# A change to a kernel

A Trainium2 kernel in raw Bass. Each change is traced through the code before it is run; then its result is given, and at the end why.

## The inputs

The reference program's inputs, by name, type and shape:

~~~text
x: float32 [4, 512, 512]
ctx_1024: float32 [4, 512, 256]
g_xattn: float32 [1]
g_ffn: float32 [1]
L0_xattn_Wq: float32 [128, 256]
L0_xattn_bq: float32 [128]
L0_xattn_Wk: float32 [128, 256]
L0_xattn_bk: float32 [128]
L0_ffn_router_w: float32 [8, 512]
L0_ffn_shared_gate: float32 [352, 512]
L0_ffn_shared_up: float32 [352, 512]
L0_ffn_shared_down: float32 [512, 352]
L0_ffn_w_gate: float32 [8, 352, 512]
L0_ffn_w_up: float32 [8, 352, 512]
L0_ffn_w_down: float32 [8, 512, 352]
~~~

## The kernel

This version passes the check below. Parts that the changes do not touch are left out, as marked.

~~~python
from contextlib import ExitStack
import concourse.bass as bass
from concourse import mybir
ALU = mybir.AluOpType
ACT = mybir.ActivationFunctionType
AX = mybir.AxisListType
F32 = mybir.dt.float32
F32R = mybir.dt.float32r
BF16 = mybir.dt.bfloat16
U32 = mybir.dt.uint32
P = 128
EPS = 1e-5
TAKEN = 1e30
TOP = 2
def at_least(eng, sem, n):
    if n > 0:
        eng.wait_ge(sem, n)
def gated_block(nc, x, xT, ctxT, small, wqk, sguT, sdT, wguT, wdT, out):
    NB, L, N = x.shape
    C = ctxT.shape[1]
    D = wqk.shape[3]
    E = wguT.shape[0]
    I = sdT.shape[0]
    LT, NT, CT = L // P, N // P, C // P
    KI = [P, P, I - 2 * P]
    IT = len(KI)
    TT = NB * LT
    TOK = TT * P
    ROW = N // 2 + 2
    DST, WT = N // 2, N // 2 + 1
    GU = 2 * I + E
    REG = P + TOK
    NE = (TOK * TOP + (P - 1) * E) // P
    SLOTS = 4
    NQ = (NE + 2) // SLOTS + 1
    last_b = NB - 1
    LATE = 1 << 15
# ... lines 38 to 45 left out
    with ExitStack() as ctx:
        def sb(name, shape, dt=F32):
            return ctx.enter_context(nc.sbuf_tensor(name, shape, dt))
# ... lines 49 to 66 left out
        unused_at = sb("unused_at", [P, NE])
        fill_at = sb("fill_at", [P, TT])
        tile_no = sb("tile_no", [P, SLOTS * NQ])
        tile_row = sb("tile_row", [P, NE])
# ... lines 71 to 81 left out
        rexp_sb = sb("rexp_sb", [P, LT, E + 1])
        mask = [sb(f"mask{i}", [P, LT, E]) for i in range(TOP)]
        picked = sb("picked", [P, LT, E])
        rv = [sb(f"rv{i}", [P, LT]) for i in range(3)]
        rank_of = sb("rank_of", [P, TOP, LT])
        second = sb("second", [P, TOP, LT])
        token = sb("token", [P, TT])
        tot = sb("tot", [P, E, LT])
# ... lines 90 to 102 stand in the diff
        erow = sb("erow", [P, NE], U32)
        padr = sb("padr", [P, ROW], U32)
        again = sb("again", [P, NE], U32)
# ... lines 106 to 116 stand in the diff
        KP = NT // 2
        wgu_lo = sb("wgu_lo", [P, KP, E, 2 * I], BF16)
        top = -(-nc.sbuf_base // 32) * 32
        def place(items, start):
            made = []
            for name, shape, dt in items:
                start = -(-start // 32) * 32
                made.append(nc.alloc_sbuf_tensor_at(name, shape, dt, offset=start))
                n = 1
                for d in shape[1:]:
                    n *= d
                start += n * (2 if dt == BF16 else 4)
            assert start <= nc.sbuf_usable_end, (start, nc.sbuf_usable_end)
            return made, start
        rows_at = top
        lnb, logits_at = place(((f"lnb{c}", [P, LT, ROW], U32) for c in range(TOP)), rows_at)
        (lgT,), top = place((("lgT", [P, L], F32),), logits_at)
        (lnT_hi, lnT_lo), lnT_end = place((
            ("lnT_hi", [P, NT, L], F32R), ("lnT_lo", [P, NT, L], F32R)), top)
        (hT_hi, hT_lo), hT_end = place((
            ("hT_hi", [P, IT, L], F32R), ("hT_lo", [P, IT, L], F32R)), lnT_end)
        (sig,), sig_end = place((("sig", [P, 2, L], F32),), hT_end)
        (cx1,), cx1_end = place((("cx1", [P, CT, L], F32),), hT_end)
        assert cx1_end <= sig_end
        (sgu_hi, sgu_lo, sd_hi, sd_lo), att = place((
            ("sgu_hi", [P, NT, GU], F32R), ("sgu_lo", [P, NT, GU], F32R),
            ("sd_hi", [P, IT, N], F32R), ("sd_lo", [P, IT, N], F32R)), sig_end)
        (xT_raw, cx, wqk_sb, q_hi, q_lo, k_hi, k_lo, prob, xT_hi, xT_lo, probT_hi, probT_lo, lnr2), _end = place((
# ... lines 145 to 147 left out
            ("probT_hi", [P, NT, L], F32R), ("probT_lo", [P, NT, L], F32R), ("lnr2", [P, LT, N], F32)), att)
        (sgu_raw,), _ = place((("sgu_raw", [P, NT, GU], F32),), top)
        (sd_raw,), _ = place((("sd_raw", [P, IT, N], F32),), lnT_end)
        held = _end - LT * N * 4
        (wgu_hi, wd_sb), w_end = place((
            ("wgu_hi", [P, NT - KP, E, 2 * I], BF16), ("wd_sb", [P, IT, E, N], BF16)), att)
        assert w_end <= held - 2 * NT * L * 4
        early_end = att + (NT - KP) * E * 2 * I * 2
        assert early_end <= att + (2 * NT * L + CT * L + CT * 2 * D + 4 * L) * 4
        (za,), za_end = place((("za", [P, TT, N], BF16),), top)
        assert za_end <= lnT_end
        (zb,), zb_end = place((("zb", [P, TT, N], BF16),), att)
        assert zb_end <= w_end
        (xt, xTb, hrow), x_end = place((
            ("xt", [P, SLOTS, ROW], U32), ("xTb", [P, 2, NT, P], BF16), ("hrow", [P, 2, IT * P], BF16)), held)
        assert x_end <= _end
        (ysb,), ysb_end = place((("ysb", [P, SLOTS, N], BF16),), rows_at)
        assert ysb_end <= logits_at
        (hTb,), hTb_end = place((("hTb", [P, 2, IT, P], BF16),), logits_at)
# ... lines 167 to 179 stand in the diff
            return wgu_lo[:, k, e, lo:lo + n] if k < KP else wgu_hi[:, k - KP, e, lo:lo + n]
        s = {n: sem(n) for n in (
            "ctx_in ctx0a_in ctx0b_in ctx1_in w_in small_in sgu_in sd_in wgu_in wgu2_in wd_in const gates split_hi split_lo "
            "stat1 rstd1 stat2 var2 rstd2 coef ln2 proj qhi qlo t2 lnThi lnTlo xThi xTlo probT probTlo eng nmax expd rden prb tp "
            "xmm x1 base lgcopy lgT lgshift rexp pick order weight rank place placed scat scat_end all_rows late rowsb rowsb2 sgate sup sigd hid hhi hlo dm shared "
            "sent packed xT_in padrows padout tabs cxt xev cgu csig ch ct cev cy yev dchain pchain hot zsum comb outd").split()}
        s_xl = [sem(f"xt_in{i}") for i in range(SLOTS)]
        s_yd = [sem(f"y_out{i}") for i in range(SLOTS)]
        s_za = [sem(f"za_in{b}") for b in range(NB)]
        s_zb = [sem(f"zb_in{i}") for i in range(TT // 2)]
        X_IN = [sem(f"x_in{b}") for b in range(NB)]
# ... lines 191 to 209 left out
            return bank[{last_b: 5, last_b - 1: 0}.get(b, 6)]
        QK_BANK = 0
        def energy_bank(b, j):
            if b == last_b:
                return bank[j % 2]
            return bank[((4, 5, 6, 7), (2, 3, 4, 5), (2, 3, 0, 1))[b][j]]
        def ln2_bank(b, j):
# ... lines 217 to 223 stand in the diff
            def load_x(b):
                sp.dma_start(acc[:, LT * b:LT * (b + 1), :], x[b].rearrange("(j p) n -> p j n", p=P)).then_inc(X_IN[b], 16)
            def load_ctx(b):
                dst, done = (cx1, "ctx1_in") if b == 1 else (cx, "ctx_in")
                sp.dma_start(dst[:], ctxT[b].rearrange("(k p) l -> p k l", p=P)).then_inc(s[done], 16)
            def load_xT(b):
                sp.dma_start(xT_raw[:], xT[b].rearrange("(k p) l -> p k l", p=P)).then_inc(s["xT_in"], 16)
            sp.dma_start(wqk_sb[:], wqk).then_inc(s["w_in"], 16)
            for k, done in enumerate(("ctx0a_in", "ctx0b_in")):
                sp.dma_start(cx[:, k, :], ctxT[0, k * P:(k + 1) * P, :]).then_inc(s[done], 16)
# ... lines 234 to 236 left out
            sp.dma_start(sgu_raw[:], sguT.rearrange("(k p) i -> p k i", p=P)).then_inc(s["sgu_in"], 16)
            for k in range(IT):
                sp.dma_start(sd_raw[0:KI[k], k, :], sdT[k * P:k * P + KI[k], :]).then_inc(s["sd_in"], 16)
            sp.wait_ge(s["proj"], 2)
            load_ctx(2)
            sp.wait_ge(s["padrows"], 1)
            for e in range(E + 1):
                sp.dma_start(xg[e * REG:e * REG + P, :], padr[:]).then_inc(s["padout"], 16)
            for b in range(1, NB):
                if b == 2:
                    sp.wait_ge(s["proj"], 6)
                    load_ctx(3)
                sp.wait_ge(s["xThi"], b)
                sp.wait_ge(s["xTlo"], b)
                load_xT(b)
# ... lines 252 to 257 stand in the diff
                if free is not None:
                    sp.wait_ge(s["xev"], free)
                row = sp.value_load(erow[0:1, u:u + 1], min_val=0, max_val=E * REG)
                sp.dma_start(xt[:, slot_, :], xg[bass.ds(row, P), :]).then_inc(s_xl[slot_], 16)
            for r in range(SLOTS):
                both = sp.value_load(late_i[0:1, r:r + 1], min_val=LATE, max_val=3 * LATE - 1)
                sp.wait_ge(s["all_rows"], both // LATE)
# ... lines 265 to 270 stand in the diff
            sp.wait_ge(s["sent"], 1)
            sent = [sp.value_load(sent_i[0:1, r:r + 1], min_val=16, max_val=16 * len(range(r, NE, SLOTS))) for r in range(SLOTS)]
            for r in range(SLOTS):
                sp.wait_ge(s_yd[r], sent[r])
            def load_za(b):
# ... lines 276 to 282 stand in the diff
                sp.wait_ge(s_yd[r], 16 * len(range(r, NE, SLOTS)))
            for i in range(0, TT, 2):
                sp.dma_start(zb[:, i:i + 2], zt[1, :, i:i + 2]).then_inc(s_zb[i // 2], 16)
            for t in range(TT):
                if t < LT * last_b:
                    sp.wait_ge(s["comb"], t + 1)
                else:
                    sp.wait_ge(s["shared"], t + 1)
                sp.dma_start(out[t * P:(t + 1) * P, :], acc[:, t, :]).then_inc(s["outd"], 16)
            sp.wait_ge(s["outd"], 16 * TT)
        @block.gpsimd
        def _(pool):
            nc.gpsimd.memset(ones[:], 1.0).then_inc(s["const"], 1)
            nc.gpsimd.memset(half[:], -0.5).then_inc(s["const"], 1)
            pool.wait_ge(s["const"], 2)
            nc.gpsimd.affine_select(out=ident[:], in_=ones[:], compare_op=ALU.is_equal, fill=0.0, base=0,
                                    pattern=[[-1, P]], channel_multiplier=1).then_inc(s["const"], 1)
            nc.gpsimd.affine_select(out=tri[:], in_=ones[:], compare_op=ALU.is_gt, fill=0.0, base=0,
                                    pattern=[[1, P]], channel_multiplier=-1).then_inc(s["const"], 1)
            pool.wait_ge(s["const"], 4)
            nc.gpsimd.tensor_copy(identb[:], ident[:]).then_inc(s["const"], 1)
            def iota(t, pattern, base, mult=0):
                nc.gpsimd.iota(t, pattern, base=base, channel_multiplier=mult,
                               allow_small_or_imprecise_dtypes=True).then_inc(s["const"], 1)
            iota(down_idx[:], [[0, LT], [-1, E]], E)
            iota(region0[:], [[REG, E]], P)
            iota(filled[:], [[REG, E + 1]], P)
            nc.gpsimd.memset(less_mean[:], -1.0 / N).then_inc(s["const"], 1)
            iota(part[:], [[0, 1]], 0, 1)
            for i in range(2 * SLOTS - 1):
                nc.gpsimd.memset(powers[:, i:i + 1], float(E ** i)).then_inc(s["const"], 1)
            iota(token[:], [[P, TT]], 0, 1)
            iota(unused_at[:], [[P, NE]], TOP * TOK, 1)
# ... lines 316 to 321 stand in the diff
            nc.gpsimd.memset(padr[:], 0).then_inc(s["padrows"], 1)
            nc.gpsimd.memset(mark[:], 0.0).then_inc(s["all_rows"], 1)
            chain = [0]
            def link(ins):
                chain[0] += 1
                ins.then_inc(s["pchain"], 1)
                pool.wait_ge(s["pchain"], chain[0])
            def gate(c):
                return tg[:, c:c + 1].to_broadcast([P, LT])
            def factor1(b):
                pool.wait_ge(s["stat1"], LT * (b + 1))
                link(nc.gpsimd.tensor_scalar(ve[0][:], mv[0][:, :, 1], EPS, None, ALU.add))
                link(nc.gpsimd.tensor_tensor(rs[0][:], ve[0][:], half[:], ALU.pow))
                nc.gpsimd.tensor_tensor(rs[0][:], rs[0][:], gate(0), ALU.mult).then_inc(s["rstd1"], 1)
            def factors2(b):
# ... lines 337 to 341 left out
                link(nc.gpsimd.tensor_tensor(grow[:], rs[1][:], gate(1), ALU.mult))
                link(nc.gpsimd.tensor_tensor(grow[:], grow[:], ones[:, 0:LT], ALU.add))
                link(nc.gpsimd.tensor_tensor(drop[:], rs[1][:], gate(2), ALU.mult))
                nc.gpsimd.tensor_tensor(drop[:], drop[:], mv[1][:, :, 0], ALU.mult).then_inc(s["coef"], 1)
            def x_low(b):
                pool.wait_ge(s["xThi"], b + 1)
                at_least(pool, s["xmm"], LT * b)
                nc.gpsimd.tensor_tensor(xT_lo[:], xT_raw[:], xT_hi[:].bitcast(F32), ALU.subtract).then_inc(s["xTlo"], 1)
# ... lines 350 to 355 left out
            nc.gpsimd.tensor_tensor(sgu_lo[:], sgu_raw[:], sgu_hi[:].bitcast(F32), ALU.subtract).then_inc(s["split_lo"], 1)
            for k in range(KP):
                pool.dma_start(wgu_lo[:, k], wguT[:, k * P:(k + 1) * P, :].rearrange("e p i -> p e i")).then_inc(s["wgu_in"], 16)
            def down_low():
                for k in range(IT):
                    pool.wait_ge(s["split_hi"], 2 + k)
                    nc.gpsimd.tensor_tensor(sd_lo[0:KI[k], k, :], sd_raw[0:KI[k], k, :], sd_hi[0:KI[k], k, :].bitcast(F32),
                                            ALU.subtract).then_inc(s["split_lo"], 1)
            def hidden_low(b, c):
                n = IT * b + c
                m = KI[ORDER[c]]
                pool.wait_ge(s["hhi"], n + 1)
                nc.gpsimd.tensor_tensor(hT_lo[0:m, ORDER[c], :], sig[0:m, n % 2, :], hT_hi[0:m, ORDER[c], :].bitcast(F32),
# ... lines 369 to 377 stand in the diff
                        out=xg, out_offset=bass.IndirectOffsetOnAxis(ap=slot[:, c, j:j + 1], axis=0),
                        in_=lnb[c][:, j, :], in_offset=None).then_inc(s["scat" if b < last_b else "scat_end"], 16)
            def rows_copy(b):
                pool.wait_ge(s["ln2"], LT * (b + 1))
                if b:
                    pool.wait_ge(s["scat"], 16 * TOP * LT * b)
                nc.gpsimd.tensor_copy(lnb_rows[0], lnr2[:]).then_inc(s["rowsb"], 1)
            for b in range(last_b - 1):
                factors2(b)
                if b:
                    factor1(b + 1)
                rows_copy(b)
                if b == 0:
# ... lines 391 to 397 stand in the diff
                hidden_low(b, 0)
                hidden_low(b, 1)
                scatter(b, 0)
                hidden_low(b, 2)
                scatter(b, 1)
            b = last_b - 1
# ... lines 404 to 407 left out
            pool.wait_ge(s["xTlo"], NB)
# ... lines 409 to 421 left out
            pool.wait_ge(s["scat_end"], 16 * TOP * LT)
            nc.gpsimd.memset(mark[:], 0.0).then_inc(s["all_rows"], 1)
            def send(u, r):
                pool.wait_ge(s["yev"], u + 1)
                nc.gpsimd.indirect_dma_start(
                    out=z, out_offset=bass.IndirectOffsetOnAxis(ap=dest[:, u:u + 1], axis=0),
# ... lines 428 to 431 left out
        def _(pe):
# ... lines 433 to 477 left out
            def mix(b, rows=range(LT)):
                pe.wait_ge(s["probTlo"], LT * (b + 1))
                pe.wait_ge(s["xTlo"], b + 1)
                for j in rows:
                    if j >= 2:
                        pe.wait_ge(s["x1"], LT * b + j - 1)
                    elif b == last_b:
                        pe.wait_ge(s["shared"], LT * (b - 2) + j + 3)
                    elif b:
                        pe.wait_ge(s["place"], b)
# ... lines 488 to 501 left out
            def turn_logits(b):
# ... lines 503 to 507 left out
                elif b:
                    pe.wait_ge(s["shared"], LT * b)
# ... lines 510 to 535 left out
            def wide_free(b, c, half_):
                n = IT * b + c
                if b == last_b and c == 2:
                    pe.wait_ge(*((s["xev"], NE) if half_ == 0 else (s["cev"], NE)))
# ... lines 540 to 545 left out
                elif b == last_b - 1 and c == 1:
                    pe.wait_ge(s["place"], b + 1)
# ... lines 548 to 553 left out
            def down(b, j, parts=range(IT)):
# ... lines 555 to 557 left out
                if parts[0] == 0:
                    if b == last_b:
                        pe.wait_ge(*((s["yev"], NE) if j < 2 else (s["ch"], NE)))
                    elif j >= 2:
                        pe.wait_ge(s["shared"], LT * b + j - 1)
# ... lines 563 to 590 left out
            pe.wait_ge(s["const"], CONSTS)
# ... lines 592 to 679 left out
            def rows_in(u, r, q):
                pe.wait_ge(s_xl[r], 16 * (q + 1))
                at_least(pe, s["xev"], u)
                for k in range(NT):
                    mm = pe.transpose(bankXT[:, k * P:(k + 1) * P], xtb[:, r, k * P:(k + 1) * P], identb[:])
                mm.then_inc(s["cxt"], 1)
            def wide(u, v, e):
                pe.wait_ge(s["xev"], u + 1)
                at_least(pe, s["ch"], u - 1)
                for half_ in range(2):
                    for k in range(NT):
                        mm = pe.matmul(bank[2 * v + half_][:, 0:I], xTb[:, v, k, :], wgu(k, bass.ds(e, 1), half_ * I, I),
                                       start=(k == 0), stop=(k == NT - 1))
                mm.then_inc(s["cgu"], 1)
            def turn_hidden(u, v):
                pe.wait_ge(s["ch"], u + 1)
                at_least(pe, s["cev"], u)
                for k in range(IT):
# ... lines 698 to 705 stand in the diff
                    mm = pe.matmul(bank[6 + v][:, :], hTb[0:KI[k], v, k, :], wd_sb[0:KI[k], k, bass.ds(e, 1), :],
                                   start=(k == 0), stop=(k == IT - 1))
                mm.then_inc(s["cy"], 1)
            def step(q, r, ids):
# ... lines 710 to 716 stand in the diff
                if u < NE:
                    wide(u, r % 2, ids[r + SLOTS - 1])
            pe.wait_ge(s["lgshift"], 2 * NB)
            pe.wait_ge(s["place"], NB)
            rows_in(0, 0, 0)
            down(b, LT - 1)
            pe.wait_ge(s["hid"], IT * last_b + 2)
# ... lines 724 to 727 left out
            ids = experts(0)
            for u in range(NE + 3):
                q, r = divmod(u, SLOTS)
                if r == SLOTS - 1 and u + 1 < NE + 3:
                    coming = experts(q + 1)
                step(q, r, ids)
                if r == SLOTS - 1:
                    ids = coming
            def routed(t):
                pe.wait_ge(s_za[t // LT], 16)
                pe.wait_ge(s_zb[t // 2], 16)
                at_least(pe, s["comb"], t - len(Z_BANK) + 1)
                if t == 2:
                    pe.wait_ge(s["sigd"], IT * NB)
                if t == 3:
                    pe.wait_ge(s["hid"], IT * NB)
# ... lines 744 to 773 left out
        def _(act):
# ... lines 775 to 795 left out
            def rows_again(b):
                act.wait_ge(s["ln2"], LT * (b + 1))
                at_least(act, s["scat"], 16 * TOP * LT * b)
                act.copy(lnb_rows[1], lnr2[:]).then_inc(s["rowsb2"], 1)
# ... lines 800 to 841 left out
            act.wait_ge(s["const"], CONSTS)
# ... lines 843 to 860 left out
            def choice_exp(b):
                act.wait_ge(s["lgshift"], 2 * (b + 1))
                at_least(act, s["weight"], b)
                act.activation(rexp_sb[:], shifted[:], ACT.Exp).then_inc(s["rexp"], 1)
# ... lines 865 to 944 left out
            def sigmoid(u, v):
                act.wait_ge(s["cgu"], u + 1)
                at_least(act, s["ch"], u - 1)
                act.activation(sigc[:, v, :], bank[2 * v][:, 0:I], ACT.Sigmoid).then_inc(s["csig"], 1)
# ... lines 949 to 952 left out
            def step(q, r):
                u = SLOTS * q + r
                if 1 <= u <= NE:
                    sigmoid(u - 1, (r - 1) % 2)
                if 2 <= u <= NE + 1:
                    hidden_out(u - 2, r % 2)
# ... lines 959 to 963 left out
        def _(dve):
            V = nc.vector
            chain = [0]
            def link(ins):
                chain[0] += 1
                ins.then_inc(s["dchain"], 1)
                dve.wait_ge(s["dchain"], chain[0])
# ... lines 971 to 973 left out
            def variance(b):
                dve.wait_ge(s["stat2"], LT * (b + 1))
                V.tensor_scalar(ve[1][:], mv[1][:, :, 1], EPS, None, ALU.add).then_inc(s["var2"], 1)
# ... lines 977 to 979 left out
            def qk_low(b):
                for n, (dst, hi, bias) in enumerate(((q_lo, q_hi, bq_sb), (k_lo, k_hi, bk_sb))):
                    dve.wait_ge(s["qhi"], 2 * b + n + 1)
                    V.scalar_tensor_tensor(out=dst[:], in0=bank[QK_BANK + n][:, :], scalar=bias, in1=hi[:].bitcast(F32),
                                           op0=ALU.add, op1=ALU.subtract).then_inc(s["qlo"], 1)
            def row_max(b, j):
                dve.wait_ge(s["eng"], LT * b + j + 1)
                V.tensor_reduce(nmx[:, j:j + 1], energy_bank(b, j)[:, :], AX.X, ALU.max, negate=True).then_inc(s["nmax"], 1)
            def over_sum(b, j):
                dve.wait_ge(s["expd"], LT * b + j + 1)
                at_least(dve, s["prb"], LT * b)
                V.reciprocal(rden[:, j:j + 1], den[:, j:j + 1]).then_inc(s["rden"], 1)
            def centred(j):
                dve.wait_ge(s["rden"], j + 1)
                dve.wait_ge(s["prb"], j)
                V.tensor_scalar(prob[:, j, :], energy_bank(0, j)[:, :], rden[:, j:j + 1], -1.0 / N, ALU.mult, ALU.add).then_inc(s["prb"], 1)
            def residual(b, rows=range(LT)):
# ... lines 997 to 1000 left out
                for j in rows:
                    t = LT * b + j
                    dve.wait_ge(s["xmm"], t + 1)
                    V.scalar_tensor_tensor(out=acc[:, t, :], in0=bank[6 + j % 2][:, :], scalar=rs[0][:, j:j + 1],
                                           in1=acc[:, t, :], op0=ALU.mult, op1=ALU.add).then_inc(s["x1"], 1)
# ... lines 1006 to 1009 left out
            def ln2_apply(b):
# ... lines 1011 to 1018 left out
                for j in range(LT):
                    t = LT * b + j
                    V.tensor_scalar(lnr2[:, j, :], acc[:, t, :], mv[1][:, j, 0:1], rs[1][:, j:j + 1],
                                    ALU.subtract, ALU.mult).then_inc(s["ln2"], 1)
            def low(dst, hi, src, b, done_hi, done_lo, j):
                tok = slice(j * P, (j + 1) * P)
                dve.wait_ge(s[done_hi], LT * b + j + 1)
                V.tensor_tensor(dst[:, :, tok], src[:, :].rearrange("p (k l) -> p k l", k=NT),
                                hi[:, :, tok].bitcast(F32), ALU.subtract).then_inc(s[done_lo], 1)
# ... lines 1028 to 1030 left out
            def ln2_low(b, j):
                if b < last_b:
                    at_least(dve, s["sup"], IT * b)
# ... lines 1034 to 1036 left out
            def over_e(v):
                return v.rearrange("p (j a) -> p j a", a=1).to_broadcast([P, v.shape[1], E])
            def choose(b):
                lg = logit_bank(b)[:, 0:LT * E].rearrange("p (j e) -> p j e", e=E)
                dve.wait_ge(s["lgT"], b + 1)
                at_least(dve, s["order"], TOP * b)
                for c in range(TOP):
                    among = lg if c == 0 else ra[1][:]
                    link(V.tensor_reduce(rv[c][:], among, AX.X, ALU.max))
                    link(V.tensor_tensor(ra[2][:], among, over_e(rv[c][:]), ALU.is_equal))
                    link(V.tensor_tensor(ra[2][:], ra[2][:], down_idx[:], ALU.mult))
                    link(V.tensor_reduce(rank_of[:, c, :], ra[2][:], AX.X, ALU.max))
                    link(V.tensor_tensor(mask[c][:], down_idx[:], over_e(rank_of[:, c, :]), ALU.is_equal))
                    if c == 0:
                        link(V.scalar_tensor_tensor(out=ra[1][:], in0=mask[c][:], scalar=-TAKEN, in1=lg,
                                                    op0=ALU.mult, op1=ALU.add))
                V.tensor_tensor(picked[:], mask[0][:], mask[1][:], ALU.add).then_inc(s["pick"], 1)
                V.tensor_tensor(shifted[:, :, 0:E], lg, over_e(rv[0][:]), ALU.subtract).then_inc(s["lgshift"], 1)
                V.tensor_tensor(shifted[:, :, E], rv[1][:], rv[0][:], ALU.subtract).then_inc(s["lgshift"], 1)
                if b:
                    dve.wait_ge(s["scat"], 16 * TOP * LT * b)
                for c in range(TOP):
# ... lines 1059 to 1069 stand in the diff
                link(V.tensor_copy(tot[:], totals))
                flat = lambda v: v[:].rearrange("p e j -> p (e j)")
                link(V.tensor_tensor_scan(flat(upto), flat(reset), flat(tot), 0.0, ALU.mult, ALU.add))
                link(V.tensor_tensor(before[:], upto[:], tot[:], ALU.subtract))
                link(V.tensor_tensor(before[:], before[:],
                                     filled[:, 0:E].rearrange("p (e a) -> p e a", a=1).to_broadcast([P, E, LT]), ALU.add))
                link(V.tensor_tensor(filled[:, 0:E], filled[:, 0:E], upto[:, :, LT - 1], ALU.add))
# ... lines 1077 to 1100 stand in the diff
                link(V.tensor_scalar(limit[:], limit[:], filled[:, 0:1], -float(P), ALU.add, ALU.add))
            def tables_rows():
                link(V.tensor_tensor(big2[:], start, across(skip), ALU.mult))
# ... lines 1104 to 1125 stand in the diff
                mine = powers[:].rearrange("p (a i) -> p a i", a=1)
                V.tensor_tensor(digits[:, :, 0:SLOTS - 1], steps[:, 0:NQ, 1:SLOTS],
                                mine[:, :, 0:SLOTS - 1].to_broadcast([P, NQ, SLOTS - 1]), ALU.mult)
                link(V.tensor_tensor(digits[:, :, SLOTS - 1:], steps[:, 1:NQ + 1, :],
                                     mine[:, :, SLOTS - 1:].to_broadcast([P, NQ, SLOTS]), ALU.mult))
                link(V.tensor_reduce(epack[:], digits[:], AX.X, ALU.add))
                V.tensor_copy(epack_i[:], epack[:]).then_inc(s["packed"], 1)
            def tables_sent():
                link(V.tensor_scalar(slot_rows[:], tile_no[:].rearrange("p (q r) -> p r q", r=SLOTS), tend[:, E - 2:E - 1], None, ALU.is_lt))
                link(V.tensor_reduce(slot_sum[:], slot_rows[:], AX.X, ALU.add))
                V.tensor_scalar(sent_i[:], slot_sum[:], 1.0, 16.0, ALU.max, ALU.mult).then_inc(s["sent"], 1)
            def shared_hidden(b, c):
                n = IT * b + c
                m = KI[ORDER[c]]
                dve.wait_ge(s["sigd"], n + 1)
                dve.wait_ge(s["sup"], sup_at(b, c))
                V.tensor_tensor(sig[0:m, n % 2, :], sig[0:m, n % 2, :], up_bank(b, c)[0:m, :], ALU.mult).then_inc(s["hid"], 1)
            def hidden_low(b, c):
# ... lines 1144 to 1147 left out
                V.tensor_tensor(hT_lo[0:m, k, :], sig[0:m, n % 2, :], hT_hi[0:m, k, :].bitcast(F32),
                                ALU.subtract).then_inc(s["hlo"], 1)
            def shared_out(b, j):
                t = LT * b + j
                dve.wait_ge(s["dm"], t + 1)
                dve.wait_ge(s["base"], t + 1)
                V.scalar_tensor_tensor(out=acc[:, t, :], in0=down_bank(b, j)[:, :], scalar=tg[:, 1:2],
                                       in1=acc[:, t, :], op0=ALU.mult, op1=ALU.add).then_inc(s["shared"], 1)
            V.memset(hot, 0.0).then_inc(s["hot"], 1)
            dve.wait_ge(s["small_in"], 16)
            for n, (dst, hi, bias) in ((1, (k_lo, k_hi, bk_sb)), (0, (q_lo, q_hi, bq_sb))):
                dve.wait_ge(s["qhi"], 2 - n)
                V.scalar_tensor_tensor(out=dst[:], in0=bank[QK_BANK + n][:, :], scalar=bias, in1=hi[:].bitcast(F32),
                                       op0=ALU.add, op1=ALU.subtract).then_inc(s["qlo"], 1)
# ... lines 1162 to 1171 left out
            dve.wait_ge(s["const"], CONSTS)
# ... lines 1173 to 1230 left out
            shared_out(b - 1, 1)
            ln2_low(b, 2)
            ln2_low(b, 3)
            shared_out(b - 1, 2)
            prob_low(last_b, 0)
            prob_low(last_b, 1)
            shared_out(b - 1, 3)
# ... lines 1238 to 1244 left out
            shared_hidden(b, 0)
# ... lines 1246 to 1250 left out
            ln2_low(last_b, 1)
            shared_hidden(b, 1)
            ln2_low(last_b, 2)
            ln2_low(last_b, 3)
            hidden_low(b, 1)
            choose(last_b)
            shared_hidden(b, 2)
# ... lines 1258 to 1282 stand in the diff
                dve.wait_ge(s["csig"], u + 1)
                at_least(dve, s["ct"], u - 1)
                V.tensor_tensor(hrow[:, v, 0:I], sigc[:, v, :], bank[2 * v + 1][:, 0:I], ALU.mult).then_inc(s["ch"], 1)
# ... lines 1286 to 1293 stand in the diff
                u = SLOTS * q + r
                if 1 <= u <= NE:
                    hidden(u - 1, (r - 1) % 2)
                if 3 <= u:
# ... lines 1298 to 1310 stand in the diff
                V.scalar_tensor_tensor(out=acc[:, t, :], in0=bank[Z_BANK[t % len(Z_BANK)]][:, :], scalar=tg[:, 1:2],
                                       in1=acc[:, t, :], op0=ALU.mult, op1=ALU.add).then_inc(s["comb"], 1)
            shared_hidden(last_b, 2)
            hidden_low(last_b, 2)
            for t in range(LT * last_b):
                add_routed(t)
            for j in range(LT):
                shared_out(last_b, j)
# ... lines 1319 to 1342 left out
~~~

## The check

Each version is built for the chip and then run in the instruction-level simulator with its race detector on. The run must end, and the outputs must be finite and agree with the reference within bounds. A version can fail by a data race, a semaphore race, a deadlock, NaN or inf, wrong values, a read of memory that it has not written, or a refusal by the build. The simulator fills memory that was never written with NaN and refuses most reads of bytes that still belong to an earlier tile.

## Change 1, to the kernel above

~~~diff
--- before.py
+++ after.py
@@ -90,13 +90,10 @@
         upto = sb("upto", [P, E, LT])
         before = sb("before", [P, E, LT])
         filled = sb("filled", [P, E + 1])
-        cwg = sb("cwg", [P, TOP, LT])
         slot = sb("slot", [P, TOP, LT], U32)
         cnt = sb("cnt", [P, E])
         ntile = sb("ntile", [P, E])
         tend = sb("tend", [P, E])
-        skip = sb("skip", [P, E])
-        ahead = sb("ahead", [P, E])
         etab = sb("etab", [P, SLOTS * (NQ + 1)])
         powers = sb("powers", [P, 2 * SLOTS - 1])
         epack_i = sb("epack_i", [P, NQ], U32)
@@ -106,11 +103,10 @@
         sent_i = sb("sent_i", [P, SLOTS], U32)
         dest = sb("dest", [P, NE], U32)
         wt = sb("wt", [P, NE], U32)
-        late_in = sb("late_in", [P, E - 1])
-        late_of = sb("late_of", [P, SLOTS, E - 1])
-        late = sb("late", [P, SLOTS])
+        look = sb("look", [P, 3, E])
+        ahead, skip, late_by = look[:, 0, :], look[:, 1, :], look[:, 2, :]
         late_i = sb("late_i", [P, SLOTS], U32)
-        first = sb("first", [P, SLOTS])
+        tile_row_late = sb("tile_row_late", [P, SLOTS])
         mark = sb("mark", [P, 1])
         warm = sb("warm", [P, 1])
         acc = sb("acc", [P, TT, N])
@@ -167,13 +163,16 @@
         assert hTb_end <= top
         (sigc,), sigc_end = place((("sigc", [P, 2, I], F32),), lnT_end - LT * N * 2)
         assert sigc_end <= lnT_end
-        (epack, slot_rows, slot_sum, tf, digits, big, big2, limit, over), big_end = place((
+        (begun, looked, found, first_row, first_lim, first_over, late, first_of, epack, slot_rows, slot_sum, tf, digits, big, big2, limit, over), big_end = place((
+            ("begun", [P, SLOTS, E], F32), ("looked", [P, 3, SLOTS, E], F32), ("found", [P, 3, SLOTS], F32),
+            ("first_row", [P, SLOTS], F32), ("first_lim", [P, SLOTS], F32), ("first_over", [P, SLOTS], F32),
+            ("late", [P, SLOTS], F32), ("first_of", [P, SLOTS], F32),
             ("epack", [P, NQ], F32), ("slot_rows", [P, SLOTS, NQ], F32), ("slot_sum", [P, SLOTS], F32),
             ("tf", [P, NE], F32),
             ("digits", [P, NQ, 2 * SLOTS - 1], F32),
             ("big", [P, max(NE, TT), E], F32), ("big2", [P, NE, E], F32), ("limit", [P, NE], F32), ("over", [P, NE], F32)),
-            held + SLOTS * ROW * 4)
-        assert big_end <= _end
+            top)
+        assert big_end <= lnT_end - LT * N * 2
         xtb = xt[:].rearrange("p s r -> p (s r)").bitcast(BF16).rearrange("p (s r) -> p s r", s=SLOTS)
         lnb_rows = [v[:].rearrange("p j r -> p (j r)").bitcast(BF16).rearrange("p (j r) -> p j r", j=LT)[:, :, 0:N] for v in lnb]
         def wgu(k, e, lo, n):
@@ -217,7 +216,7 @@
             return bank[(6, 7, 2, 3)[j]] if b == 0 else turn_bank(False, j)
         turn_bank = lambda first, j: bank[2 + j if first else 4 + j % 2]
         hot = wgu_lo[:, 0, 0, 0:512]
-        CONSTS = 18 + 2 * SLOTS - 1
+        CONSTS = 20 + 2 * SLOTS - 1
         block = ctx.enter_context(nc.Block())
         @block.sync
         def _(sp):
@@ -252,6 +251,8 @@
                 load_x(b)
             sp.wait_ge(s["padout"], 16 * (E + 1))
             sp.wait_ge(s["scat"], 16 * TOP * LT * last_b)
+            sp.wait_ge(s["rowsb"], NB)
+            sp.wait_ge(s["rowsb2"], NB)
             sp.wait_ge(s["late"], 1)
             sp.wait_ge(s["t2"], TT)
             def load_tile(u, slot_, free):
@@ -265,6 +266,7 @@
                 row = nc.s_assert_within(both % LATE, 0, E * REG, skip_runtime_bounds_check_because="a row of xg by the table")
                 sp.dma_start(xt[:, r, :], xg[bass.ds(row, P), :]).then_inc(s_xl[r], 16)
             sp.wait_ge(s["all_rows"], 2)
+            sp.wait_ge(s["tabs"], 1)
             for u in range(SLOTS, NE):
                 load_tile(u, u % SLOTS, u - SLOTS + 1)
             zt = z[0:TOP * TOK, :].rearrange("(c t p) n -> c p t n", c=TOP, p=P)
@@ -276,7 +278,7 @@
                 sp.dma_start(za[:, LT * b:LT * (b + 1)], zt[0, :, LT * b:LT * (b + 1)]).then_inc(s_za[b], 16)
             for b in range(last_b):
                 load_za(b)
-            sp.wait_ge(s["ch"], NE)
+            sp.wait_ge(s["cgu"], NE)
             load_za(last_b)
             sp.wait_ge(s["cy"], NE)
             for r in range(SLOTS):
@@ -316,6 +318,8 @@
             iota(fill_at[:], [[P, TT]], 0)
             iota(tile_no[:], [[1, SLOTS * NQ]], 0)
             iota(tile_row[:], [[P, NE]], P)
+            iota(tile_row_late[:], [[P, SLOTS]], P + LATE)
+            nc.gpsimd.memset(look[:, 2, E - 1:E], 0.0).then_inc(s["const"], 1)
             nc.gpsimd.memset(etab[:], 0.0).then_inc(s["const"], 1)
             nc.gpsimd.memset(reset[:, :, 1:LT], 1.0).then_inc(s["const"], 1)
             nc.gpsimd.memset(reset[:, :, 0:1], 0.0).then_inc(s["const"], 1)
@@ -369,9 +373,8 @@
                                         ALU.subtract).then_inc(s["hlo"], 1)
             def scatter(b, c):
                 pool.wait_ge(s["order"], TOP * (b + 1))
-                pool.wait_ge(s["placed"], b + 1)
+                pool.wait_ge(s["placed"], TOP * b + c + 1)
                 pool.wait_ge(s["weight"], b + 1)
-                link(nc.gpsimd.tensor_copy(lnb[c][:].bitcast(F32)[:, :, WT], cwg[:, c, :]))
                 pool.wait_ge(s[("rowsb", "rowsb2")[c]], b + 1)
                 for j in range(LT):
                     nc.gpsimd.indirect_dma_start(
@@ -391,7 +394,7 @@
                     down_low()
                     pool.wait_ge(s["padout"], 16 * (E + 1))
                 if b == 0:
-                    pool.wait_ge(s["placed"], 1)
+                    pool.wait_ge(s["placed"], TOP)
                 x_low(b + 1)
                 if b == 0:
                     factor1(1)
@@ -698,8 +701,8 @@
                     mm = pe.transpose(bankHT[:, k * P:(k + 1) * P], hrow[:, v, k * P:(k + 1) * P], identb[:])
                 mm.then_inc(s["ct"], 1)
             def narrow(u, v, e):
-                if u == 0:
-                    pe.wait_ge(s["shared"], LT * last_b)
+                if u < 2:
+                    pe.wait_ge(s["shared"], LT * last_b - 1 + u)
                 pe.wait_ge(s["cev"], u + 1)
                 at_least(pe, s["yev"], u - 1)
                 for k in range(IT):
@@ -710,7 +713,12 @@
                 u = SLOTS * q + r
                 if 2 <= u <= NE + 1:
                     turn_hidden(u - 2, r % 2)
-                if u >= 3:
+                if u in (2, 3):
+                    wide(u, r % 2, ids[r + SLOTS - 1])
+                    narrow(u - 2, r % 2, ids[r + 1])
+                    rows_in(u + 1, (r + 1) % SLOTS, q + 1 if r == SLOTS - 1 else q)
+                    return
+                if u >= 5:
                     narrow(u - 3, (r - 3) % 2, ids[r])
                 if u + 1 < NE:
                     rows_in(u + 1, (r + 1) % SLOTS, q + 1 if r == SLOTS - 1 else q)
@@ -1059,11 +1067,12 @@
                     link(V.tensor_tensor(second[:, c, :], rank_of[:, c, :], rank_of[:, 1 - c, :], ALU.is_lt))
                     V.scalar_tensor_tensor(out=lnb[c][:, :, DST], in0=second[:, c, :], scalar=float(TOK),
                                            in1=token[:, LT * b:LT * (b + 1)], op0=ALU.mult, op1=ALU.add).then_inc(s["order"], 1)
+            weight_at = [v[:].bitcast(F32)[:, :, WT] for v in lnb]
             def weights(b):
                 dve.wait_ge(s["rexp"], b + 1)
                 link(V.tensor_reduce(rv[0][:], rexp_sb[:, :, 0:E], AX.X, ALU.add))
-                link(V.reciprocal(cwg[:, 0, :], rv[0][:]))
-                V.tensor_tensor(cwg[:, 1, :], cwg[:, 0, :], rexp_sb[:, :, E], ALU.mult).then_inc(s["weight"], 1)
+                link(V.reciprocal(weight_at[0], rv[0][:]))
+                V.tensor_tensor(weight_at[1], weight_at[0], rexp_sb[:, :, E], ALU.mult).then_inc(s["weight"], 1)
             def places(b):
                 dve.wait_ge(s["rank"], b + 1)
                 totals = rank_bank(b)[:, LT * E:2 * LT * E].rearrange("p (j e) -> p e j", e=E)
@@ -1077,24 +1086,37 @@
                 V.tensor_tensor(ra[0][:], rank_bank(b)[:, 0:LT * E].rearrange("p (j e) -> p j e", e=E),
                                 before[:].rearrange("p e j -> p j e"), ALU.add).then_inc(s["place"], 1)
                 dve.wait_ge(s["place"], b + 1)
+                at_least(dve, s["scat"], 16 * TOP * LT * b)
                 for c in range(TOP):
                     link(V.tensor_tensor(ra[2][:], mask[c][:], ra[0][:], ALU.mult))
                     link(V.tensor_reduce(rv[c][:], ra[2][:], AX.X, ALU.add))
-                at_least(dve, s["scat"], 16 * TOP * LT * b)
-                link(V.tensor_copy(slot[:, 0, :], rv[0][:]))
-                V.tensor_copy(slot[:, 1, :], rv[1][:]).then_inc(s["placed"], 1)
-            across = lambda v: v[:].rearrange("p (a e) -> p a e", a=1).to_broadcast([P, NE, E])
+                    V.tensor_copy(slot[:, c, :], rv[c][:]).then_inc(s["placed"], 1)
+            across = lambda v, n=NE: v.rearrange("p (a e) -> p a e", a=1).to_broadcast([P, n, E])
             start = big[:, 0:NE]
             def tables_tiles():
                 link(V.tensor_tensor(cnt[:], filled[:, 0:E], region0[:], ALU.subtract))
-                link(V.tensor_tensor(ahead[:], filled[:, 1:E + 1], filled[:, 0:E], ALU.subtract))
+                link(V.tensor_tensor(ahead, filled[:, 1:E + 1], filled[:, 0:E], ALU.subtract))
                 parts = big[:].rearrange("p t e -> p (t e)")[:, 0:E * TT].rearrange("p (e j) -> p e j", e=E)
                 link(V.tensor_tensor(parts, cnt[:].rearrange("p (e a) -> p e a", a=1).to_broadcast([P, E, TT]),
                                      fill_at[:].rearrange("p (a j) -> p a j", a=1).to_broadcast([P, E, TT]), ALU.is_gt))
                 link(V.tensor_reduce(ntile[:], parts, AX.X, ALU.add))
                 link(V.tensor_tensor_scan(tend[:], ones[:, 0:E], ntile[:], 0.0, ALU.mult, ALU.add))
-                link(V.tensor_scalar(skip[:], ntile[:], -float(P), float(REG), ALU.mult, ALU.add))
-                link(V.tensor_tensor(start, over_e(tile_no[:, 0:NE]), across(tend), ALU.is_ge))
+                link(V.tensor_scalar(skip, ntile[:], -float(P), float(REG), ALU.mult, ALU.add))
+            def tables_first():
+                added = upto[:, :, LT - 1]
+                link(V.tensor_tensor(late_by[:, 0:E - 1], added[:, 1:E], added[:, 0:E - 1], ALU.subtract))
+                link(V.tensor_tensor(begun[:], over_e(tile_no[:, 0:SLOTS]), across(tend[:], SLOTS), ALU.is_ge))
+                link(V.tensor_tensor(looked[:], begun[:].rearrange("p (a t) e -> p a t e", a=1).to_broadcast([P, 3, SLOTS, E]),
+                                     look[:].rearrange("p c (a e) -> p c a e", a=1).to_broadcast([P, 3, SLOTS, E]), ALU.mult))
+                link(V.tensor_reduce(found[:], looked[:], AX.X, ALU.add))
+                link(V.tensor_tensor(first_row[:], found[:, 1, :], tile_row_late[:], ALU.add))
+                link(V.tensor_scalar(first_lim[:], found[:, 0, :], filled[:, 0:1], float(LATE - P), ALU.add, ALU.add))
+                link(V.tensor_tensor(first_over[:], first_row[:], first_lim[:], ALU.subtract))
+                link(V.scalar_tensor_tensor(out=late[:], in0=first_over[:], scalar=0.0, in1=found[:, 2, :], op0=ALU.min, op1=ALU.add))
+                link(V.tensor_scalar(late[:], late[:], added[:, 0:1], 0.0, ALU.add, ALU.is_gt))
+                link(V.tensor_tensor(first_of[:], first_row[:], first_lim[:], ALU.min))
+                V.scalar_tensor_tensor(out=late_i[:], in0=late[:], scalar=float(LATE), in1=first_of[:],
+                                       op0=ALU.mult, op1=ALU.add).then_inc(s["late"], 1)
             def tables_limits():
                 link(V.tensor_tensor(big2[:], start, across(ahead), ALU.mult))
                 link(V.tensor_reduce(limit[:], big2[:], AX.X, ALU.add))
@@ -1104,22 +1126,12 @@
                 link(V.tensor_reduce(tf[:], big2[:], AX.X, ALU.add))
                 link(V.tensor_tensor(tf[:], tf[:], tile_row[:], ALU.add))
                 V.tensor_tensor(erow[:], tf[:], limit[:], ALU.min).then_inc(s["tabs"], 1)
-            def tables_late():
-                added = upto[:, :, LT - 1]
+            def tables_again():
                 link(V.tensor_tensor(over[:], tf[:], limit[:], ALU.subtract))
-                link(V.tensor_tensor(first[:], tf[:, 0:SLOTS], limit[:, 0:SLOTS], ALU.min))
-                link(V.tensor_tensor(late_in[:], added[:, 1:E], added[:, 0:E - 1], ALU.subtract))
-                link(V.tensor_tensor(late_of[:], start[:, 0:SLOTS, 0:E - 1],
-                                     late_in[:].rearrange("p (a e) -> p a e", a=1).to_broadcast([P, SLOTS, E - 1]), ALU.mult))
-                link(V.tensor_reduce(late[:], late_of[:], AX.X, ALU.add))
-                link(V.scalar_tensor_tensor(out=late[:], in0=over[:, 0:SLOTS], scalar=0.0, in1=late[:], op0=ALU.min, op1=ALU.add))
-                link(V.tensor_scalar(late[:], late[:], added[:, 0:1], 0.0, ALU.add, ALU.is_gt))
-                link(V.scalar_tensor_tensor(out=late[:], in0=late[:], scalar=float(LATE), in1=first[:], op0=ALU.mult, op1=ALU.add))
-                V.tensor_scalar(late_i[:], late[:], float(LATE), None, ALU.add).then_inc(s["late"], 1)
-            def tables_again():
                 link(V.scalar_tensor_tensor(out=again[:], in0=over[:], scalar=part[:], in1=unused_at[:],
                                             op0=ALU.is_gt, op1=ALU.mult))
             def tables_experts():
+                link(V.tensor_tensor(start, over_e(tile_no[:, 0:NE]), across(tend[:]), ALU.is_ge))
                 link(V.tensor_reduce(tf[:], start, AX.X, ALU.add))
                 link(V.tensor_scalar(etab[:, SLOTS:SLOTS + NE], tf[:], float(E - 1), None, ALU.min))
                 steps = etab[:].rearrange("p (q r) -> p q r", r=SLOTS)
@@ -1258,25 +1270,13 @@
             weights(last_b)
             places(last_b)
             hidden_low(b, 2)
-            dve.wait_ge(s["rowsb"], NB)
-            dve.wait_ge(s["rowsb2"], NB)
-            tables_tiles()
-            tables_limits()
-            tables_rows()
-            tables_late()
-            shared_out(b, 0)
-            shared_hidden(last_b, 0)
-            shared_out(b, 1)
-            shared_hidden(last_b, 1)
-            tables_again()
-            shared_out(b, 2)
-            tables_experts()
-            tables_sent()
-            link(V.memset(hrow[:, :, I:IT * P], 0.0))
             def rows_out(u, r):
                 dve.wait_ge(s["cxt"], u + 1)
                 at_least(dve, s["cgu"], u - 1)
-                V.tensor_tensor(dest[:, u:u + 1], xt[:, r, DST:DST + 1], again[:, u:u + 1], ALU.max)
+                if u < 3:
+                    V.tensor_copy(dest[:, u:u + 1], xt[:, r, DST:DST + 1])
+                else:
+                    V.tensor_tensor(dest[:, u:u + 1], xt[:, r, DST:DST + 1], again[:, u:u + 1], ALU.max)
                 V.tensor_copy(wt[:, u:u + 1], xt[:, r, WT:WT + 1])
                 V.tensor_copy(xTb[:, r % 2], bankXT[:, 0:N].rearrange("p (k l) -> p k l", k=NT)).then_inc(s["xev"], 1)
             def hidden(u, v):
@@ -1286,8 +1286,6 @@
             def result(u, v, slot_, q):
                 dve.wait_ge(s["cy"], u + 1)
                 at_least(dve, s_yd[slot_], 16 * q)
-                if u == 0:
-                    dve.wait_ge(s["all_rows"], 2)
                 V.tensor_scalar(ysb[:, slot_, :], bank[6 + v][:, :], wt[:, u:u + 1].bitcast(F32), None,
                                 ALU.mult).then_inc(s["yev"], 1)
             def step(q, r):
@@ -1298,13 +1296,33 @@
                     result(u - 3, (r - 3) % 2, (r - 3) % SLOTS, q if r == 3 else q - 1)
                 if u + 1 < NE:
                     rows_out(u + 1, (r + 1) % SLOTS)
+            tables_tiles()
+            tables_first()
+            shared_out(b, 0)
+            tables_experts()
+            shared_hidden(last_b, 0)
+            shared_out(b, 1)
+            shared_hidden(last_b, 1)
+            dve.wait_ge(s["rowsb"], NB)
+            dve.wait_ge(s["rowsb2"], NB)
+            link(V.memset(hrow[:, :, I:IT * P], 0.0))
             rows_out(0, 0)
+            tables_limits()
+            rows_out(1, 1)
+            shared_out(b, 2)
+            rows_out(2, 2)
+            hidden(0, 0)
+            tables_rows()
+            hidden(1, 1)
             shared_out(b, 3)
-            step(0, 0)
+            tables_again()
+            V.tensor_tensor(dest[:, 0:3], dest[:, 0:3], again[:, 0:3], ALU.max)
+            rows_out(3, 3)
+            tables_sent()
+            for u in range(3, NE + 3):
+                step(u // SLOTS, u % SLOTS)
             hidden_low(last_b, 0)
             hidden_low(last_b, 1)
-            for u in range(1, NE + 3):
-                step(u // SLOTS, u % SLOTS)
             def add_routed(t):
                 dve.wait_ge(s["zsum"], t + 1)
                 dve.wait_ge(s["base"], t + 1)
~~~

### Trace

1. The diff, hunk by hunk.
- `cwg`, `skip`, `ahead`, `late_in`, `late_of`, `first` go; `look` [P,3,E] and `tile_row_late` come.
- Table scratch gains eight buffers and moves from `held + SLOTS*ROW*4` to `top`.
- `CONSTS` 18 to 20 (plus 7). Sync gains waits on `rowsb`, `rowsb2`, `tabs`; before `load_za(last_b)` the wait on `ch` becomes `cgu`.
- Pool: two more constants; `scatter` loses its weight copy and waits `placed` per choice.
- PE: `narrow` waits `shared` 11 and 12; `step` reordered at u = 2, 3.
- DVE: weights go straight to `lnb`, `slot` is written per choice, `tables_first` replaces `tables_late`, the tail is reordered, and `all_rows` 2 leaves `result`.

2. Constants. The additions are `iota(tile_row_late...)`, one increment, and `memset(look[:, 2, E-1:E])`, one increment. 18 + 2 = 20. Column E-1 of `late_by` is thus written before DVE's CONSTS wait passes; `tables_first` writes columns 0..E-2. All of `look` is defined before `looked` reads it: `ahead` and `skip` come from `tables_tiles`.

3. Values in `tables_first`. Row is found[1] + P + LATE + P*t; limit is found[0] + filled[0] + LATE - P. Their difference loses LATE, so it equals the old `over`. The minimum carries one LATE, and `late*LATE` adds another, so `both // LATE` is 1 or 2 as before, and `both % LATE` is the row. Values stay below 3*32768, exact in fp32.

4. Weights and places. `weight_at[c]` is column WT of `lnb[c]`, outside the bf16 columns 0:N filled by the row copies. `choose(b)` has already waited on `scat` for 16*TOP*LT*b, so the previous scatters have read it. The write of choice 1 reads choice 0 after a `link`. `placed` goes 1, 2, 3, 4; `scatter(b,c)` wants 2b+c+1, and `x_low` after batch 0 wants 2. These match.

5. Scratch at `top`. Does PE still read `lnT_hi` for the last batch? `ln2_low` waits for `sup` only if `b < last_b`, and `assert w_end <= held - 2 * NT * L * 4` reserves the probT place; this suggests the last batch's copy lies there, though its deciding lines are left out. Batch 2's hidden work (`shared_hidden(b, 2)`) waits on `sup` before the tables. `za` lands on the scratch too, but `load_za` waits on `sent`, issued after `tables_again`. The end is held below `sigc` by an assert.

6. `xt`, `xTb`, `hrow` lie over `lnr2`. Sync now waits for both row copies before loading `xt`; DVE waits for both before the `hrow` memset and `rows_out(0,0)`. Moving the tables ahead of these waits is harmless, since scratch is no longer there.

7. PE order. u=0: rows_in(1), wide(0). u=1: rows_in(2), wide(1). u=2: turn_hidden(0), wide(2), narrow(0), rows_in(3). u=3: turn_hidden(1), wide(3), narrow(1), rows_in(4). u=4: turn_hidden(2), rows_in(5), wide(4). u=5: turn_hidden(3), narrow(2). Each tile appears once. Expert digits: tile t of q=0 is ids[3+t]; narrow(0) takes ids[r+1] = ids[3], narrow(1) ids[4]. Right.

8. Deadlock? DVE `rows_out(0)` needs cxt 1, which PE issues before `down(b, 3)`; that wants shared 10, given by `shared_out(b,1)`, earlier on DVE. PE wants hid 11, given before `rows_out(0)`. `rows_out(2)` wants cgu 1, which needs `packed`, already given. wide(2) wants xev 3 and ch 1; wide(3) wants xev 4 and ch 2. narrow(0) wants shared 11, from `shared_out(b,2)` before `rows_out(2)`. narrow(1) wants 12, before `rows_out(3)`. `rows_out(3)` needs cxt 4, after narrow(0), and cgu 2. No cycle. Whether bank 6 is free at shared 11 depends on `down_bank`, which is left out.

9. `dest`. Tiles 0..2 are copied raw, then maxed with `again` after `tables_again`'s linked write. Links on later DVE instructions in the FIFO cover the copies. `send(0)` waits yev 1, which comes from step(0,3), later than the max. Closed.

10. The removed `all_rows` wait. `ysb` lies at `rows_at`, on `lnb`, from which the last scatters read. `result(0)` now follows `rows_out(3)`, which follows the load of tile 3, for which sync waits on `all_rows` >= 1 or 2 depending on `late_i`. If any of the first four tiles is late, the order holds; otherwise `result(0)` can overwrite scatter sources. Tile 4's unconditional wait for 2 comes too late, because `result(0)` precedes `rows_out(4)` in step(0,3). This depends on the routing: with roughly four tiles per expert, tile 3 would usually hold last-batch rows. A possible race, not a certain one.

11. The changed za wait. `sigc` is placed at `lnT_end - LT*N*2`. `za` starts at `top` and is TT*N*2 = 16*N*2 = 32N bytes with LT = 4, L = 512; lnT is 2*NT*L*4 = 32N bytes. So `za[:, 12:16]`, the target of `load_za(last_b)`, starts exactly on `sigc`. The readers and writers of `sigc` are `act.activation(sigc[:, v, :], ...)` after `cgu` >= u+1, and DVE `hidden`, which reads it and increments `ch`. `load_za(last_b)` formerly waited `ch` >= NE, after the last read. Now it waits `cgu` >= NE, the very event that lets `sigmoid(NE-1)` begin.

12. Could an earlier sync wait cover it? Sync has waited `xev` >= NE-SLOTS and `s_yd[r]` >= `sent[r]`. `sent` counts tiles below `tend[E-2]`, those of all experts but the last, with at least one per slot; it leaves the last expert's tiles and padding tiles uncovered. With v = (NE-1) % 2, `sigmoid(NE-1)` writes one half of `sigc`, and `hidden(NE-1)` reads it, neither ordered with the DMA. `wide(NE-1)` waits only ch >= NE-2, so even tile NE-2's read need not be finished. Nothing else follows on sync before the DMA. The DMA write and ScalarE's write, and DVE's read, hit the same bytes unordered. This holds whatever the routing, unless `sent` covered tile NE-3 or a later one.

13. Weighing. Indices, counts and arithmetic hold. The `sigc` overlap is a missing order in the normal case; the `ysb` overlap is a second, data-dependent one. Both are data races, and a detector should report one before any wrong value matters. The forecast is a data race, most likely between `load_za(last_b)` and `sigmoid` or `hidden` of the last tile.

Verdict before the run: it fails with a data race (chance of passing: 6 in 100).

### Result

The version failed with a data race.

~~~text
RaceCondition: Single-core race (core 0)
WRITE(za_79) without proper synchronization with prior op READ(sigc_86) which is DVE instruction #562, but this WRITE is only synchronized with DVE instructions through #561. The current op is SDMA packets on HWDGE queue of SP (qSPDynamicHW) engines 0,1,2,3,4,5,6,7,8,9,10,11,12,13,14,15 (#69 on engine 0).
Prior Instruction I-7564 : DVE TensorTensor wait:S[ct]>=36 out=[dt.bfloat16@hrow_83_set+384:[[768, 128], [1, 352]]] in=[dt.float32@sigc_86_set+352:[[704, 128], [1, 352]], dt.float32@bank3_set:[[512, 128], [1, 352]]] op=AluOpType.mult  update:S[ch]++1
Current Instruction I-797 :  SP DMACopy wait:S[cgu]>=39 out=[dt.bfloat16@za_79_set+6144:[[8192, 128], [512, 4], [1, 512]]] in=[dt.bfloat16@z_set+786432:[[512, 128], [65536, 4], [1, 512]]] queue=qSPDynamicHW mode=Copy oob_is_err=True cce_op=AluOpType.bypass single_packet=False ant_dge_precooked=True  update:S[za_in3]+=16
~~~

## Trying a fix

Steps 11 and 12 found it. `za_79` is batch 3's load, released by `cgu` 39; `sigc_86+352`, `bank3` and `ct` 36 mark `hidden(37)`, DVE #562. `wide(38)` covers only `ch` 37. Waiting for `ch` 39 cures it. Step 10's dropped `all_rows` wait, the same slip, returns too.

~~~diff
--- before.py
+++ after.py
@@ -279,5 +279,5 @@
             for b in range(last_b):
                 load_za(b)
-            sp.wait_ge(s["cgu"], NE)
+            sp.wait_ge(s["ch"], NE)
             load_za(last_b)
             sp.wait_ge(s["cy"], NE)
@@ -1287,4 +1287,6 @@
                 dve.wait_ge(s["cy"], u + 1)
                 at_least(dve, s_yd[slot_], 16 * q)
+                if u == 0:
+                    dve.wait_ge(s["all_rows"], 2)
                 V.tensor_scalar(ysb[:, slot_, :], bank[6 + v][:, :], wt[:, u:u + 1].bitcast(F32), None,
                                 ALU.mult).then_inc(s["yev"], 1)
~~~

`ch` 39 follows the last read of `sigc`, and `hidden(38)` itself follows the last sigmoid, so the load finds the bytes free. `all_rows` 2 puts the first `ysb` write after the last scatters for any routing. Neither wait changes a count or a space. A cycle through Pool's left-out lines is unlikely. The main risk is a fault hidden behind this one, such as the later `hidden_low` calls for the last batch. Chance of passing: 83 in 100.

The patched version passed the check.

The pass confirms that waiting for `ch` 39 removes the reported race: the load follows the last read of `sigc`, with no more order than that overlap needs. It gives up the earlier start of the last `za` load. The restored `all_rows` wait closes step 10's gap for any routing by the printed lines, but no run tested it alone. Pool's left-out lines were guessed at, and the patched version was not run on a chip.

## Why change 1 failed

The deciding rule comes from the Trainium skill's architecture overview: engines run in parallel, and only a semaphore orders them. Before the change, `sp.wait_ge(s["ch"], NE)` protected `sigc`, and `dve.wait_ge(s["all_rows"], 2)` in `result` protected the scatter sources under `ysb`. A chip can be harmed: the DMA may replace gate values before they are read, or `sigmoid(38)` may write over loaded `za` rows (not run).

The trace in hindsight. Steps 11 and 12 decided it, by the `sigc` overlap and "`wide(NE-1)` waits only ch >= NE-2". Step 13 has a false detail: "most likely between `load_za(last_b)` and `sigmoid` or `hidden` of the last tile". The reported read belongs to tile NE-2. Step 5 guessed where the last batch's transposed copy lies, and step 8 left `down_bank` open; both rest on left-out lines, and the patched version's pass supports them for the simulator only. Step 10's `ysb` overlap was not reported in the failing run.

To carry over. When a wait before a write into reused bytes is dropped or moves to an earlier stage of a pipeline, list every buffer placed under the destination. Check that the waits that remain put the write after the last reader and writer of each, including the tile before the last.
